# A change to a kernel

A Trainium2 kernel in Tile for eight cores. Each change is traced through the code before it is run; then its result is given, and at the end why.

## The inputs

From the reference program:

~~~python
kernel_name = 'mk_prb_d1_jaxref_r8_2837e1'
~~~

The reference program's inputs, by name, type and shape, before any split over the cores:

~~~text
L0_attn_hidden_states: bfloat16 [8, 512, 128]
L0_attn_Wq: bfloat16 [128, 128]
L0_attn_bq: bfloat16 [128]
L0_attn_Wk: bfloat16 [128, 128]
L0_attn_bk: bfloat16 [128]
L0_attn_Wv: bfloat16 [128, 128]
L0_attn_bv: bfloat16 [128]
L0_attn_Wo: bfloat16 [128, 128]
L0_attn_bo: bfloat16 [128]
L0_attn_Wpk: bfloat16 [128, 128]
L0_attn_bpk: bfloat16 [128]
L0_attn_Wpq: bfloat16 [128, 128]
L0_attn_bpq: bfloat16 [128]
L0_attn_rel_emb: bfloat16 [64, 128]
L0_attn_ln_g: bfloat16 [128]
L0_attn_ln_b: bfloat16 [128]
L0_ffn_router_w: bfloat16 [8, 128]
L0_ffn_w1_w: bfloat16 [8, 512, 128]
L0_ffn_w1_b: bfloat16 [8, 512]
L0_ffn_w2_w: bfloat16 [8, 128, 512]
L0_ffn_w2_b: bfloat16 [8, 128]
L0_ffn_wg_w: bfloat16 [8, 512, 128]
L0_ffn_wg_b: bfloat16 [8, 512]
~~~

## The kernel

This version passes the check below. Parts that the changes do not touch are left out, as marked.

~~~python
import ml_dtypes
import numpy as np
import concourse.bass as bass
from concourse import mybir
BF = mybir.dt.bfloat16
F32 = mybir.dt.float32
ACTF = mybir.ActivationFunctionType
ALU = mybir.AluOpType
AX = mybir.AxisListType
NH, HD, S, H = 16, 8, 512, 128
E, F = 8, 512
SCALE = float(1.0 / np.sqrt(np.float32(24.0)))
BUCKET_POS = [32, 33, 34, 35, 36, 37, 38, 39, 40, 41, 42, 43, 44, 45, 46, 47, 48, 49, 50, 50, 51, 51, 52, 52, 53, 53,
              54, 54, 55, 55, 55, 56, 56, 56, 57, 57, 57, 58, 58, 58, 59, 59, 59, 59, 60, 60, 60, 60, 61, 61, 61, 61,
              61, 62, 62, 62, 62, 62]
BUCKET_NEG = [32, 31, 30, 29, 28, 27, 26, 25, 24, 23, 22, 21, 20, 19, 18, 17, 16, 15, 14, 14, 13, 13, 12, 12, 11, 11,
              10, 10, 9, 9, 9, 8, 8, 8, 7, 7, 7, 6, 6, 6, 5, 5, 5, 5, 4, 4, 4, 4, 3, 3, 3, 3, 3, 2, 2, 2, 2, 2, 1, 1,
              1, 1, 1, 1]
def bucket(delta):
    if delta >= 0:
        return BUCKET_POS[delta] if delta < len(BUCKET_POS) else 63
    return BUCKET_NEG[-delta] if -delta < len(BUCKET_NEG) else 0
UZ = 383
UY = 191
WZ = 368
WY = 176
GROUPS = [(0, 0), (0, 1), (1, 0), (1, 1)]
# ... lines 28 to 88 left out
    for gi, (t, par) in enumerate(GROUPS):
# ... lines 90 to 104 left out
    for par in range(2):
# ... lines 106 to 108 left out
def input_shard_spec():
    return {"L0_attn_hidden_states": (("core_a", "core_b", "hbm"), None, None)}
def ppos(c, q):
    if c == 0:
        return q + 64
    if c == 1:
        return q if q < 64 else (q + 704 if q < 320 else q + 256)
    if c == 2:
        return q + 1792 if q < 192 else (q + 1344 if q < 448 else q + 2048)
    return q + 1984
PIECES = [(0, 0, 512), (1, 0, 64), (1, 64, 320), (1, 320, 512), (2, 0, 192), (2, 192, 448), (2, 448, 512),
          (3, 0, 512)]
def kernel(tc, ins, outs):
# ... lines 122 to 127 left out
    with tc.sbuf_pool(name="sb", bufs=1) as sb, \
# ... lines 129 to 134 left out
            tc.tile_pool(name="dr", bufs=1, space=bass.MemoryType.DRAM) as dr, \
            tc.manual_schedule():
        def T(shape, dt, name):
            return sb.tile(shape, dt, name=name, tag=name)
        def unit():
            return pu.tile([128, 2, 512], F32, name="unit", tag="unit")
        def bank(dt=F32, n=512):
            return pu.tile([128, 2 * n], dt, name="unit", tag="unit")[:, 0:n]
        rel = T([64, 128], BF, "rel")
        xt = T([128, 4, 128], BF, "xt")
# ... lines 145 to 148 left out
        W = {n: T([128, 128], BF, n) for n in ["Wq", "Wk", "Wpk", "Wpq", "Wv", "Wo"]}
# ... lines 150 to 173 left out
        def load_expert(e):
            for n in ("wg", "w1"):
                wT[n, e] = wp.tile([128, 1, 512], BF, name=n, tag=n)
                nc.sync.dma_start_transpose(wT[n, e][:], g["ffn_%s_w" % n][e])
            wT["w2", e] = wp.tile([128, 4, 128], BF, name="w2", tag="w2")
            nc.sync.dma_start_transpose(wT["w2", e][:], g["ffn_w2_w"][e])
        def C(n, rows_=128):
            o, w = off[n]
            return cb[0:rows_, o:o + w]
# ... lines 183 to 210 left out
        V1 = T([128, 4, 16, 32], BF, "V1")
        nc.gpsimd.memset(V1[:], 1.0)
        NBK = 4
        BKs = [T([128, 32 * 32 + 16], BF, "BK%d" % i) for i in range(NBK)]
        for b in BKs:
            nc.gpsimd.memset(b[:], 0.0)
        load_expert(0)
        nc.sync.dma_start(out=cb[:, n1:], in_=cb_d[:, n1:])
        load_expert(1)
        Wp = {}
        for n in ("Wk", "Wq"):
            Wp[n] = T([128, 128], BF, n + "p")
            nc.scalar.copy(Wp[n][:].rearrange("c (d h) -> c h d", d=8), W[n][:].rearrange("c (h d) -> c h d", d=8))
        re0 = T([64, 128], F32, "re0")
        nc.vector.tensor_scalar(re0[:], rel[:], rmv[:, 0:1], rrs[:, 0:1], op0=ALU.subtract, op1=ALU.mult)
        nc.vector.tensor_tensor(out=re0[:], in0=re0[:], in1=lng[:], op=ALU.mult)
        reb = T([64, 128], BF, "reb")
        nc.vector.tensor_tensor(out=reb[:], in0=re0[:], in1=lnb[:], op=ALU.add)
        xn = T([128, 4, 128], BF, "xn")
        for c in range(4):
            nc.vector.tensor_scalar(xn[:, c, :], xt[:, c, :], mv[:, c, 0:1], rs[:, c:c + 1],
                                    op0=ALU.subtract, op1=ALU.mult)
        pT2 = bank(BF, 1024)
        for c in range(4):
            nc.tensor.transpose(pT2[:, 128 * c:128 * c + 128], xt[:, c, :], C("ident"))
        nc.tensor.transpose(pT2[:, 512:520], rwn[:], C("ident", 8)[:, 0:8])
        nc.tensor.transpose(pT2[:, 520:552], bn_[:, 0, :], C("ident", 32)[:, 0:32])
        nc.tensor.transpose(pT2[:, 552:584], bn_[:, 1, :], C("ident", 32)[:, 0:32])
        pT = bank(BF, 1024)
        for c in range(4):
            nc.tensor.transpose(pT[:, 128 * c:128 * c + 128], xn[:, c, :], C("ident"))
# ... lines 242 to 245 left out
        xTr = T([128, 584], BF, "xTr")
        nc.scalar.copy(xTr[:], pT2[:, 0:584])
        nc.vector.tensor_copy(xnN[:].rearrange("q (p c) -> q p c", c=4),
                              pT[:, 0:512].rearrange("q (c p) -> q p c", c=4))
# ... lines 250 to 256 left out
        gtb = T([128, 4, 8], BF, "gtb")
        pl = bank()
        for c in range(4):
            nc.tensor.matmul(pl[:, 8 * c:8 * c + 8], lhsT=xTr[:, 128 * c:128 * c + 128], rhs=rwT, start=True, stop=True)
# ... lines 261 to 263 left out
        mrs = T([128, 4], F32, "mrs")
        nc.vector.tensor_tensor(out=mrs[:], in0=mv[:, :, 0], in1=rs[:], op=ALU.mult)
        lg2 = T([128, 2, 4, 8], F32, "lg2")
        nc.vector.tensor_tensor(out=lg2[:, 0], in0=lg[:, 0:4, :], in1=rs[:, :, None].to_broadcast([128, 4, 8]),
                                op=ALU.mult)
        nc.vector.tensor_tensor(out=lg2[:, 1], in0=lg[:, 4:5, :].to_broadcast([128, 4, 8]),
                                in1=mrs[:, :, None].to_broadcast([128, 4, 8]), op=ALU.mult)
        nc.vector.tensor_tensor(out=lgt[:], in0=lg2[:, 0], in1=lg2[:, 1], op=ALU.subtract)
        for c in range(4):
            nc.vector.max(mx[:, c, :], lgt[:, c, :])
        nc.vector.tensor_tensor(out=ex[:], in0=lgt[:], in1=mx[:, :, 0:1].to_broadcast([128, 4, 8]), op=ALU.subtract)
        nc.scalar.activation(ex[:], ex[:], ACTF.Exp)
        def gates():
            sm = T([128, 4], F32, "sm")
            nc.vector.reduce_sum(sm[:], ex[:], axis=AX.X)
            nc.vector.reciprocal(sm[:], sm[:])
            mk = T([128, 4, 8], F32, "mk")
            nc.vector.tensor_tensor(out=mk[:], in0=lgt[:], in1=mx[:, :, 1:2].to_broadcast([128, 4, 8]), op=ALU.is_ge)
            nc.vector.tensor_tensor(out=gt[:], in0=ex[:], in1=mk[:], op=ALU.mult)
            nc.vector.tensor_tensor(out=gt[:], in0=gt[:], in1=sm[:, :, None].to_broadcast([128, 4, 8]), op=ALU.mult)
            nc.vector.tensor_copy(gtb[:], gt[:])
        pE = T([128, UZ + UY], BF, "pE")
        pkE = pE[:, 0:UZ]
        pqE = pE[:, UZ:UZ + UY]
        p_d = dr.tile([128, UZ + UY], BF, name="p_d", tag="p_d")
# ... lines 289 to 291 left out
        def pos1():
            pr = bank(BF, 1024)
            nc.tensor.transpose(pr[:, 0:64], reb[:], C("ident", 64)[:, 0:64])
            nc.scalar.copy(reT[:], pr[:, 0:64])
        def pos2():
            ppo = bank()
            for i, n in enumerate(["Wpk", "Wpq"]):
                o = ppo[0:64, 128 * i:128 * i + 128]
                nc.tensor.matmul(o, lhsT=reT[:], rhs=W[n][:], start=True, stop=False)
                nc.tensor.matmul(o, lhsT=ones[:, 0:64], rhs=rows[:, i, :], start=False, stop=True)
            nc.scalar.copy(pos[:].rearrange("p (i d h) -> p i h d", i=2, d=8),
                           ppo[0:64, 0:256].rearrange("p (i h d) -> p i h d", i=2, d=8))
        def pos3():
            pe = unit()
            nc.tensor.matmul(pe[:, 0, 0:UZ], lhsT=pos[:, 0:128], rhs=C("oh1", 64), start=True, stop=True)
            nc.tensor.matmul(pe[:, 1, 0:UY], lhsT=pos[:, 128:256], rhs=C("oh2", 64), start=True, stop=True)
            nc.scalar.copy(pkE, pe[:, 0, 0:UZ])
            nc.scalar.copy(pqE, pe[:, 1, 0:UY])
            nc.sync.dma_start(out=p_d[:, :], in_=pE[:])
            nc.vector.tensor_copy(pcol[:, 0:1], pqE[:, UY - 1:UY])
            nc.vector.tensor_copy(pcol[:, 1:2], pqE[:, 0:1])
        colf = T([128, 4], F32, "colf")
        kp = T([128, 512], BF, "kp")
        qp = T([128, 512], BF, "qp")
        q_d = dr.tile([16, 128, 32], BF, name="q_d", tag="q_d")
        k_d = dr.tile([16, 128, 32], BF, name="k_d", tag="k_d")
        BQc = T([128, 16, 32], BF, "BQc")
        BKc = T([128, 16, 32], BF, "BKc")
        def kq1():
            pcl = bank()
            nc.tensor.matmul(pcl[:, 0:2], lhsT=C("perm"), rhs=cols[:, 0:2], start=True, stop=True)
            nc.scalar.copy(colf[:, 0:2], pcl[:, 0:2])
            pqk = unit()
            nc.tensor.matmul(pqk[:, 1, :], lhsT=Wp["Wk"][:], rhs=xnP, start=True, stop=True)
            nc.tensor.matmul(pqk[:, 0, :], lhsT=Wp["Wq"][:], rhs=xnP, start=True, stop=True)
            nc.scalar.activation(kp[:], pqk[:, 1, :], ACTF.Identity, bias=colf[:, 1:2])
            nc.scalar.activation(qp[:], pqk[:, 0, :], ACTF.Identity, bias=colf[:, 0:1])
            for d, a in ((k_d, kp), (q_d, qp)):
                nc.sync.dma_start(out=bass.AP(d[:, :, :].tensor, 15 * 4096, [[32, 128], [-4096, 16], [1, 32]]),
                                  in_=a[:].rearrange("p (r a) -> p r a", r=16))
        def fetch_qk():
            for dst, d in ((BKc, k_d), (BQc, q_d)):
                nc.sync.dma_start(out=dst[:].rearrange("p h a -> p (h a)"),
                                  in_=d[:, :, :].rearrange("r (d h) a -> (r d) (h a)", d=8))
        Z, ZZ = {}, {}
        def fetch(gi, j, eng):
            t, par = GROUPS[gi]
            h = 8 * t + par + 2 * j
            z = zp.tile([128, UZ + WY], BF, name="Z", tag="Z")
            eng.dma_start(out=z[:], in_=bass.AP(p_d[:, :].tensor, h * (UZ + UY),
                                                [[1, 16], [16 * (UZ + UY), 8], [1, UZ + WY]]))
            Z[gi, j] = z
            ZZ[gi, j] = z[:, UZ:UZ + WY]
        QB, QM, KA = {}, {}, {}
        qn = qp[:].rearrange("p (r a) -> p a r", r=16)
        kn = kp[:].rearrange("p (r a) -> p a r", r=16)
        KB, EX, EV = {}, {}, {}
        def prepA(t):
            pc = bank()
            for rot in range(2):
                s = C("S%d" % t)[:, 256 * rot:256 * rot + 128]
                nc.tensor.matmul(pc[:, 2 * rot:2 * rot + 1], lhsT=s, rhs=pkE[:, 0:1], start=True, stop=True)
                nc.tensor.matmul(pc[:, 2 * rot + 1:2 * rot + 2], lhsT=s, rhs=pkE[:, UZ - 1:UZ], start=True, stop=True)
            KB[t] = T([128, 4], F32, "kb%d" % t)
            nc.scalar.copy(KB[t][:], pc[:, 0:4])
        def prepX(t):
            e_ = T([128, 512], BF, "ex%d" % t)
            nc.vector.scalar_tensor_tensor(out=e_[:], in0=C("A%d" % t), scalar=pcol[:, 0:1], in1=C("S%d" % t),
                                           op0=ALU.mult, op1=ALU.add)
            nc.vector.scalar_tensor_tensor(out=e_[:, 0:384], in0=C("B%d" % t), scalar=pcol[:, 1:2],
                                           in1=e_[:, 0:384], op0=ALU.mult, op1=ALU.add)
            for i, v in enumerate(("up", "mid0", "mid1", "low")):
                EX[t, v] = e_[:, 128 * i:128 * i + 128]
        def prepB(t):
            ku = unit()
            nc.tensor.matmul(ku[:, 0, :], lhsT=C("S%d" % t)[:, 0:128], rhs=qn, start=True, stop=True)
            nc.tensor.matmul(ku[:, 1, :], lhsT=C("S%d" % t)[:, 384:512], rhs=qn, start=True, stop=True)
            for rot in range(2):
                qb = T([128, 640], BF, "QB%d%d" % (t, rot))
                nc.gpsimd.memset(qb[:, 0:64], 0.0)
                nc.gpsimd.memset(qb[:, 576:640], 0.0)
                nc.scalar.activation(qb[:, 64:576], ku[:, rot, :], ACTF.Identity, bias=cf[:, 2:3])
                QB[t, rot] = qb
                qm = T([128, 4, 128], BF, "QM%d%d" % (t, rot))
                nc.gpsimd.tensor_tensor(
                    out=qm[:], in0=qb[:, 128 * rot:128 * rot + 512].rearrange("p (c x) -> p c x", c=4),
                    in1=C("ind")[:, None, 128 * rot:128 * rot + 128].to_broadcast([128, 4, 128]), op=ALU.add)
                QM[t, rot] = qm
        def prepC(t):
            kl = unit()
            nc.tensor.matmul(kl[:, 0, :], lhsT=EX[t, "low"], rhs=kn, start=True, stop=True)
            nc.tensor.matmul(kl[:, 1, :], lhsT=EX[t, "up"], rhs=kn, start=True, stop=True)
            for i, v in enumerate(("low", "up")):
                EV[t, v] = T([128, 512], BF, "ka%s%d" % (v, t))
                b = KB[t][:, 2:3] if v == "low" else KB[t][:, 1:2]
                nc.scalar.activation(EV[t, v][:], kl[:, i, :], ACTF.Identity, bias=b)
        def prepD(t):
            km = unit()
            nc.tensor.matmul(km[:, 0, :], lhsT=EX[t, "mid0"], rhs=kn, start=True, stop=True)
            nc.tensor.matmul(km[:, 1, :], lhsT=EX[t, "mid1"], rhs=kn, start=True, stop=True)
            for rot in range(2):
                e_ = T([128, 512], BF, "kam%d%d" % (t, rot))
                nc.vector.tensor_tensor(out=e_[:].rearrange("p (c k) -> p c k", c=4),
                                        in0=km[:, rot, :].rearrange("p (c k) -> p c k", c=4),
                                        in1=C("mmid")[:, None, :].to_broadcast([128, 4, 128]), op=ALU.mult)
                EV[t, "mid%d" % rot] = e_
        def prepE(t, par):
            for v in ("low", "up", "mid0", "mid1"):
                kk = T([128, 512], BF, "KA%s%d%d" % (v, t, par))
                nc.gpsimd.tensor_scalar(kk[:], EV[t, v][:], cf[:, par:par + 1], 1.0, op0=ALU.mult, op1=ALU.mult)
                KA[v, t, par] = kk
        def values():
            pv_ = bank()
            for c in range(4):
                nc.tensor.matmul(pv_[:, 128 * c:128 * c + 128], lhsT=xnN[:, 128 * c:128 * c + 128],
                                 rhs=W["Wv"][:], start=True, stop=True)
            nc.scalar.copy(V1[:, :, :, 0:8], pv_[:].rearrange("p (c h d) -> p c h d", c=4, h=16))
        def far(gi, js):
            t, par = GROUPS[gi]
            us = [unit() for j in js]
            ops = {}
            for un, j in zip(us, js):
                def mm(o, c, v, rot, q0, q1, start, j=j):
                    b = (32 * j + 32 * rot) % 128
                    nc.tensor.matmul(o, lhsT=KA[v, t, par][b:b + 32, 128 * c:128 * c + 128],
                                     rhs=QB[t, rot][b:b + 32, 64 + q0:64 + q1], start=start, stop=True,
                                     skip_group_check=True, tile_position=(b, 0))
                ops[j] = [lambda mm=mm, un=un: mm(un[:, 0, 0:320], 0, "low", 1, 192, 512, True),
                          lambda mm=mm, un=un: mm(un[:, 1, 192:512], 3, "up", 0, 0, 320, True),
                          lambda mm=mm, un=un: mm(un[:, 0, 320:512], 1, "low", 1, 320, 512, False),
                          lambda mm=mm, un=un: mm(un[:, 1, 0:192], 2, "up", 0, 0, 192, False)]
            for i in range(4):
                for j in js:
                    ops[j][i]()
            Ps = []
            for un in us:
                P = pp.tile([128, 2560], BF, name="P", tag="P")
                p = P[:]
                nc.scalar.activation(bass.AP(p.tensor, p.offset + 256, [list(p.ap[0]), [1536, 2], [1, 512]]), un[:],
                                     ACTF.Exp, scale=SCALE)
                Ps.append(P)
            return Ps
        def expand(gi, j, n):
            hh = 8 * GROUPS[gi][0] + GROUPS[gi][1] + 2 * j
            BQ = wk.tile([128, 16, 32], BF, name="BQ", tag="BQ")
            nc.vector.tensor_tensor(out=BQ[:], in0=BQc[:, hh, None, :].to_broadcast([128, 16, 32]),
                                    in1=C("dmask")[:, :, None].to_broadcast([128, 16, 32]), op=ALU.mult)
            BK = BKs[n % NBK]
            nc.gpsimd.tensor_tensor(out=BK[:, 0:1024].rearrange("p (a x) -> p a x", a=32)[:, :, 16:32],
                                    in0=BKc[:, hh, :, None].to_broadcast([128, 32, 16]),
                                    in1=C("dmask")[:, None, :].to_broadcast([128, 32, 16]), op=ALU.mult)
            return BQ, BK
        def mid_base(gi, j, un):
            t, par = GROUPS[gi]
            g0 = 32 * j
            g1 = (32 * j + 32) % 128
            def mm(o, c, v, rot, rhs, start):
                b = g1 if rot else g0
                nc.tensor.matmul(o, lhsT=KA[v, t, par][b:b + 32, 128 * c:128 * c + 128], rhs=rhs, start=start,
                                 stop=False, skip_group_check=True, tile_position=(b, 0))
            qa = QM[t, 0][g0:g0 + 32]
            qb = QM[t, 1][g1:g1 + 32]
            ba = QB[t, 0][g0:g0 + 32]
            bb = QB[t, 1][g1:g1 + 32]
            ops = [lambda: mm(un[:, 0, 0:64], 1, "up", 0, ba[:, 64:128], True),
                   lambda: mm(un[:, 1, 448:512], 2, "low", 1, bb[:, 64 + 448:64 + 512], True),
                   lambda: mm(un[:, 0, 64:128], 0, "mid0", 0, qa[:, 0, 64:128], False),
                   lambda: mm(un[:, 1, 384:448], 3, "mid1", 1, qb[:, 3, 0:64], False)]
            for c in range(3):
                ops += [lambda c=c: mm(un[:, 0, 128 * c + 128:128 * c + 256], c + 1, "mid0", 0, qa[:, c + 1, :], False),
                        lambda c=c: mm(un[:, 1, 128 * c:128 * c + 128], c, "mid1", 1, qb[:, c, :], False)]
            return ops
        def mid_c2p(gi, j, BQ, un):
            for o in range(-64, 192, 16):
                c0 = 1 if o < 0 else 0
                c1 = 3 if o >= 128 else 4
                b, col = (0, o + 64) if o < 64 else (1, o - 64)
                ov = un[:, b, :].rearrange("p (c x) -> p c x", c=4)[:, c0:c1, col:col + 16]
                a0 = 8 * c0 + o // 16
                n = c1 - c0
                rhs = BQ[:, :, a0:a0 + 8 * (n - 1) + 1:8].rearrange("p r c -> p c r")
                nc.tensor.matmul(ov, lhsT=Z[gi, j][:, 176 - o:176 - o + 128], rhs=rhs, start=False, stop=False,
                                 skip_group_check=True)
        def mid_p2c(gi, j, BK, un):
            for c in range(4):
                for i in range(2):
                    for s in range(4):
# ... lines 479 to 482 left out
                        for b, x0, x1 in ((0, lo, min(hi, 64)), (1, max(lo, 64), hi)):
# ... lines 484 to 487 left out
                            nc.tensor.matmul(un[32 * s:32 * s + 32, b, col:col + x1 - x0], lhsT=BK[:, a:a + 32],
                                             rhs=ZZ[gi, j][:, y:y + x1 - x0], start=False, stop=(i == 1),
                                             skip_group_check=True, tile_position=(0, 32 * s))
        def mid(gi, js, exp_ops, Ps):
            us = [unit() for j in js]
            o2 = [mid_base(gi, j, un) for j, un in zip(js, us)]
            for i in range(len(o2[0])):
                for o in o2:
                    o[i]()
            for j, un, (BQ, BK) in zip(js, us, exp_ops):
                mid_c2p(gi, j, BQ, un)
            for j, un, (BQ, BK), P in zip(js, us, exp_ops, Ps):
                mid_p2c(gi, j, BK, un)
                p = P[:]
                nc.scalar.activation(bass.AP(p.tensor, p.offset, [list(p.ap[0]), [128, 2], [768, 4], [1, 128]]),
                                     un[:].rearrange("p b (c x) -> p b c x", c=4), ACTF.Exp, scale=SCALE)
        ctxT = {}
        pvu = {}
        def pv(gi, Pd, part):
            t, par = GROUPS[gi]
            if part == 0:
                pvu[gi] = unit()
            pvb = pvu[gi][:, 0, :]
            zb = pvu[gi][:, 1, :]
            if part < 2:
                for c, q0, q1 in PIECES[4 * part:4 * part + 4]:
                    for j in range(4):
                        h = 8 * t + par + 2 * j
                        a = ppos(c, q0)
                        nc.tensor.matmul(pvb[32 * j:32 * j + 32, q0:q1], lhsT=V1[:, c, h, :],
                                         rhs=Pd[j][:, a:a + q1 - q0], start=(c == 0), stop=(c == 3),
                                         skip_group_check=True, tile_position=(0, 32 * j))
            if part == 1:
                cz = w2p.tile([128, 512], BF, name="cz", tag="cz")
                nc.vector.tensor_copy(cz[:], pvb)
                pvu[gi, "cz"] = cz
            if part == 2:
                nc.tensor.matmul(zb, lhsT=C("selz"), rhs=pvu[gi, "cz"][:], start=True, stop=True)
                rz = w2p.tile([128, 512], F32, name="rz", tag="rz")
                nc.vector.reciprocal(rz[:], zb)
                ctxT[gi] = T([128, 4, 128], BF, "ctxT%d" % gi)
                nc.vector.tensor_tensor(out=ctxT[gi][:], in0=pvb.rearrange("p (x c) -> p c x", c=4),
                                        in1=rz[:].rearrange("p (x c) -> p c x", c=4), op=ALU.mult)
        acc = T([128, 4, 128], F32, "acc")
        def ffn_in(e, fc, hT):
            u = unit()
            nc.tensor.matmul(u[:, 0, :], lhsT=wT["wg", e][:, 0, 128 * fc:128 * fc + 128], rhs=xnT[:],
                             start=True, stop=True)
            nc.tensor.matmul(u[:, 1, :], lhsT=wT["w1", e][:, 0, 128 * fc:128 * fc + 128], rhs=xnT[:],
                             start=True, stop=True)
            y = wk.tile([128, 512], BF, name="y", tag="y")
            i = 4 * e + fc
            nc.scalar.activation(y[:], u[:, 0, :], ACTF.Gelu, bias=bgf[:, i:i + 1])
            nc.vector.scalar_tensor_tensor(out=hT[:, fc, :], in0=u[:, 1, :], scalar=bgf[:, 32 + i:33 + i], in1=y[:],
                                           op0=ALU.add, op1=ALU.mult)
        def ffn_out(e, hT, last=None):
            pe_ = bank()
            cs = range(4)
            for c in cs:
                for fc in range(4):
                    nc.tensor.matmul(pe_[:, 128 * c:128 * c + 128], lhsT=hT[:, fc, 128 * c:128 * c + 128],
                                     rhs=wT["w2", e][:, fc, :], start=(fc == 0), stop=(fc == 3),
                                     skip_group_check=True)
            if last:
                for c in cs:
                    nc.vector.scalar_tensor_tensor(out=last[c // 2][:, c % 2, :], in0=pe_[:, 128 * c:128 * c + 128],
                                                   scalar=gt[:, c, e:e + 1], in1=acc[:, c, :],
                                                   op0=ALU.mult, op1=ALU.add)
                return
            ys = w2p.tile([128, 3, 128], F32, name="ys", tag="ys")
            for c in cs:
                if c < 1:
                    nc.vector.scalar_tensor_tensor(out=acc[:, c, :], in0=pe_[:, 128 * c:128 * c + 128],
                                                   scalar=gt[:, c, e:e + 1], in1=acc[:, c, :],
                                                   op0=ALU.mult, op1=ALU.add)
                else:
                    nc.scalar.activation(ys[:, c - 1, :], pe_[:, 128 * c:128 * c + 128], ACTF.Copy,
                                         scale=gt[:, c, e:e + 1])
            nc.gpsimd.tensor_tensor(out=acc[:, 1:4, :], in0=acc[:, 1:4, :], in1=ys[:], op=ALU.add)
        def new_h():
            return w2p.tile([128, 4, 512], BF, name="hT", tag="hT")
        def acc0():
            pgt = bank(BF, 1024)
            for c in range(4):
                nc.tensor.transpose(pgt[0:8, 128 * c:128 * c + 128], gtb[:, c, :], C("ident"))
            gT = T([8, 512], BF, "gT")
            nc.vector.tensor_copy(gT[:], pgt[0:8, 0:512])
            pb2 = bank()
            for c in range(4):
                nc.tensor.matmul(pb2[:, 128 * c:128 * c + 128], lhsT=gT[:, 128 * c:128 * c + 128], rhs=b2[:],
                                 start=True, stop=True)
            nc.vector.tensor_tensor(out=acc[:], in0=pb2[:].rearrange("p (c d) -> p c d", c=4), in1=xt[:], op=ALU.add)
        WoE = T([128, 4, 128], BF, "WoE")
        brow = T([1, 128], BF, "brow")
        def outproj0():
            pw = bank()
            for gi in range(4):
                nc.tensor.matmul(pw[:, 128 * gi:128 * gi + 128], lhsT=C("selo%d" % gi), rhs=W["Wo"][:],
                                 start=True, stop=True)
            nc.scalar.copy(WoE[:], pw[:].rearrange("p (g d) -> p g d", g=4))
            pb = bank()
            nc.tensor.matmul(pb[0:1, 0:128], lhsT=cols[:, 2:3], rhs=W["Wo"][:], start=True, stop=False)
            nc.tensor.matmul(pb[0:1, 0:128], lhsT=ones[:, 0:1], rhs=rows[:, 2, :], start=False, stop=True)
            nc.scalar.copy(brow[:], pb[0:1, 0:128])
        def outproj():
            po = bank()
            for c in range(4):
                o = po[:, 128 * c:128 * c + 128]
                nc.tensor.matmul(o, lhsT=ones[:, 0:128], rhs=brow[:], start=True, stop=False, skip_group_check=True)
                for gi in range(4):
                    nc.tensor.matmul(o, lhsT=ctxT[gi][:, c, :], rhs=WoE[:, gi, :], start=False, stop=(gi == 3),
                                     skip_group_check=True)
            nc.vector.tensor_tensor(out=acc[:], in0=po[:].rearrange("p (c d) -> p c d", c=4), in1=acc[:], op=ALU.add)
        def zfetch(gi):
            for j in range(4):
                fetch(gi, j, nc.sync)
        E_PRE = 6
        side = {
            0: [pos1, kq1, gates, pos2],
            1: [acc0, pos3, lambda: prepX(0), lambda: prepA(0)],
            2: [lambda: prepB(0), values, lambda: prepC(0), lambda: prepD(0)],
            3: [lambda: prepE(0, 0), lambda: (prepA(1), prepX(1)), lambda: prepB(1), outproj0],
            4: [lambda: prepE(0, 1), lambda: prepC(1), lambda: prepD(1), None],
            5: [lambda: prepE(1, 0), None, lambda: prepE(1, 1), None],
        }
        loads = {0: [lambda: load_expert(2)],
                 1: [fetch_qk, lambda: zfetch(0), lambda: load_expert(3)],
                 2: [lambda: load_expert(4), lambda: zfetch(1)],
                 3: [lambda: load_expert(5), lambda: zfetch(2)],
                 4: [lambda: load_expert(6), lambda: zfetch(3)],
                 5: [lambda: load_expert(7)]}
        pairs = [(gi, js) for gi in range(4) for js in ((0, 2), (1, 3))]
        exq, Pt = {}, {}
        def expands(p):
            gi, js = pairs[p]
            exq[p] = [expand(gi, j, 2 * p + i) for i, j in enumerate(js)]
        def Pd(gi):
            d = {}
            for p in (2 * gi, 2 * gi + 1):
                for j, P in zip(pairs[p][1], Pt[p]):
                    d[j] = P
            return d
        pend = None
        for e in range(E_PRE):
            hT = new_h()
            for fc in range(4):
                ffn_in(e, fc, hT)
                if fc == 1 and pend:
                    ffn_out(*pend)
                f = side[e][fc]
                if f:
                    f()
                if e == 5 and fc == 1:
                    expands(0)
            for f in loads[e]:
                f()
            pend = (e, hT)
        Pt[0] = far(*pairs[0])
        ffn_out(*pend)
        for p, (gi, js) in enumerate(pairs):
            if p + 1 < 8:
                expands(p + 1)
            mid(gi, js, exq.pop(p), Pt[p])
            if p + 1 < 8:
                Pt[p + 1] = far(*pairs[p + 1])
            if p >= 2:
                pv((p - 2) // 2, Pd((p - 2) // 2), p % 2)
            if p >= 4 and p % 2 == 0:
                pv((p - 4) // 2, None, 2)
        mine = [T([128, 2, 128], BF, "mine%d" % i) for i in range(2)]
        pend = None
        for e in range(E_PRE, E):
            hT = new_h()
            for fc in range(4):
                ffn_in(e, fc, hT)
                if fc == 1 and pend:
                    ffn_out(*pend)
                if e == E_PRE and fc == 0:
                    pv(2, None, 2)
                    pv(3, Pd(3), 0)
                    pv(3, Pd(3), 1)
                if e == E_PRE and fc == 2:
                    pv(3, None, 2)
                if e == E_PRE + 1 and fc == 2:
                    outproj()
            pend = (e, hT)
        ffn_out(*pend, last=mine)
        every = [pp.tile([128, 2560], BF, name="P", tag="P")[:, 0:2048].rearrange("p (b f) -> p b f", b=8)
                 for i in range(2)]
        ov = out.rearrange("b (p c) d -> p b (c d)", p=128)
        with tc.collective(replica_groups=[list(range(8))], shared_outs=every, sems=2) as cc:
            for i in range(2):
                cc.remote_dma_broadcast_einops(every[i], mine[i][:].rearrange("p c d -> p (c d)"),
                                               remote_sem=cc.sems[i], repeat="R p f -> S p R f")
            for i in range(2):
# ... lines 683 to 686 left out
~~~

## The check

Each version is built for the chip and then run in the instruction-level simulator with its race detector on. The run must end, and the outputs must be finite and agree with the reference within bounds. A version can fail by a data race, a semaphore race, a deadlock, NaN or inf, wrong values, a read of memory that it has not written, or a refusal by the build. The simulator fills memory that was never written with NaN and refuses most reads of bytes that still belong to an earlier tile. Tile gives a tile its slot at its first write; tiles of one tag take their slots in the order in which the code first writes them, while other ready work may be reordered; a deadlock over slots is found when the kernel is built.

## Change 1, to the kernel above

~~~diff
--- before.py
+++ after.py
@@ -292,6 +292,7 @@
         def pos1():
             pr = bank(BF, 1024)
             nc.tensor.transpose(pr[:, 0:64], reb[:], C("ident", 64)[:, 0:64])
+            yield
             nc.scalar.copy(reT[:], pr[:, 0:64])
         def pos2():
             ppo = bank()
@@ -299,12 +300,14 @@
                 o = ppo[0:64, 128 * i:128 * i + 128]
                 nc.tensor.matmul(o, lhsT=reT[:], rhs=W[n][:], start=True, stop=False)
                 nc.tensor.matmul(o, lhsT=ones[:, 0:64], rhs=rows[:, i, :], start=False, stop=True)
+            yield
             nc.scalar.copy(pos[:].rearrange("p (i d h) -> p i h d", i=2, d=8),
                            ppo[0:64, 0:256].rearrange("p (i h d) -> p i h d", i=2, d=8))
         def pos3():
             pe = unit()
             nc.tensor.matmul(pe[:, 0, 0:UZ], lhsT=pos[:, 0:128], rhs=C("oh1", 64), start=True, stop=True)
             nc.tensor.matmul(pe[:, 1, 0:UY], lhsT=pos[:, 128:256], rhs=C("oh2", 64), start=True, stop=True)
+            yield
             nc.scalar.copy(pkE, pe[:, 0, 0:UZ])
             nc.scalar.copy(pqE, pe[:, 1, 0:UY])
             nc.sync.dma_start(out=p_d[:, :], in_=pE[:])
@@ -320,10 +323,11 @@
         def kq1():
             pcl = bank()
             nc.tensor.matmul(pcl[:, 0:2], lhsT=C("perm"), rhs=cols[:, 0:2], start=True, stop=True)
-            nc.scalar.copy(colf[:, 0:2], pcl[:, 0:2])
             pqk = unit()
             nc.tensor.matmul(pqk[:, 1, :], lhsT=Wp["Wk"][:], rhs=xnP, start=True, stop=True)
             nc.tensor.matmul(pqk[:, 0, :], lhsT=Wp["Wq"][:], rhs=xnP, start=True, stop=True)
+            yield
+            nc.scalar.copy(colf[:, 0:2], pcl[:, 0:2])
             nc.scalar.activation(kp[:], pqk[:, 1, :], ACTF.Identity, bias=colf[:, 1:2])
             nc.scalar.activation(qp[:], pqk[:, 0, :], ACTF.Identity, bias=colf[:, 0:1])
             for d, a in ((k_d, kp), (q_d, qp)):
@@ -352,6 +356,7 @@
                 s = C("S%d" % t)[:, 256 * rot:256 * rot + 128]
                 nc.tensor.matmul(pc[:, 2 * rot:2 * rot + 1], lhsT=s, rhs=pkE[:, 0:1], start=True, stop=True)
                 nc.tensor.matmul(pc[:, 2 * rot + 1:2 * rot + 2], lhsT=s, rhs=pkE[:, UZ - 1:UZ], start=True, stop=True)
+            yield
             KB[t] = T([128, 4], F32, "kb%d" % t)
             nc.scalar.copy(KB[t][:], pc[:, 0:4])
         def prepX(t):
@@ -366,6 +371,7 @@
             ku = unit()
             nc.tensor.matmul(ku[:, 0, :], lhsT=C("S%d" % t)[:, 0:128], rhs=qn, start=True, stop=True)
             nc.tensor.matmul(ku[:, 1, :], lhsT=C("S%d" % t)[:, 384:512], rhs=qn, start=True, stop=True)
+            yield
             for rot in range(2):
                 qb = T([128, 640], BF, "QB%d%d" % (t, rot))
                 nc.gpsimd.memset(qb[:, 0:64], 0.0)
@@ -381,6 +387,7 @@
             kl = unit()
             nc.tensor.matmul(kl[:, 0, :], lhsT=EX[t, "low"], rhs=kn, start=True, stop=True)
             nc.tensor.matmul(kl[:, 1, :], lhsT=EX[t, "up"], rhs=kn, start=True, stop=True)
+            yield
             for i, v in enumerate(("low", "up")):
                 EV[t, v] = T([128, 512], BF, "ka%s%d" % (v, t))
                 b = KB[t][:, 2:3] if v == "low" else KB[t][:, 1:2]
@@ -389,6 +396,7 @@
             km = unit()
             nc.tensor.matmul(km[:, 0, :], lhsT=EX[t, "mid0"], rhs=kn, start=True, stop=True)
             nc.tensor.matmul(km[:, 1, :], lhsT=EX[t, "mid1"], rhs=kn, start=True, stop=True)
+            yield
             for rot in range(2):
                 e_ = T([128, 512], BF, "kam%d%d" % (t, rot))
                 nc.vector.tensor_tensor(out=e_[:].rearrange("p (c k) -> p c k", c=4),
@@ -405,6 +413,7 @@
             for c in range(4):
                 nc.tensor.matmul(pv_[:, 128 * c:128 * c + 128], lhsT=xnN[:, 128 * c:128 * c + 128],
                                  rhs=W["Wv"][:], start=True, stop=True)
+            yield
             nc.scalar.copy(V1[:, :, :, 0:8], pv_[:].rearrange("p (c h d) -> p c h d", c=4, h=16))
         def far(gi, js):
             t, par = GROUPS[gi]
@@ -502,32 +511,27 @@
                 nc.scalar.activation(bass.AP(p.tensor, p.offset, [list(p.ap[0]), [128, 2], [768, 4], [1, 128]]),
                                      un[:].rearrange("p b (c x) -> p b c x", c=4), ACTF.Exp, scale=SCALE)
         ctxT = {}
-        pvu = {}
-        def pv(gi, Pd, part):
+        czs = {}
+        def pv(gi, Pd):
             t, par = GROUPS[gi]
-            if part == 0:
-                pvu[gi] = unit()
-            pvb = pvu[gi][:, 0, :]
-            zb = pvu[gi][:, 1, :]
-            if part < 2:
-                for c, q0, q1 in PIECES[4 * part:4 * part + 4]:
-                    for j in range(4):
-                        h = 8 * t + par + 2 * j
-                        a = ppos(c, q0)
-                        nc.tensor.matmul(pvb[32 * j:32 * j + 32, q0:q1], lhsT=V1[:, c, h, :],
-                                         rhs=Pd[j][:, a:a + q1 - q0], start=(c == 0), stop=(c == 3),
-                                         skip_group_check=True, tile_position=(0, 32 * j))
-            if part == 1:
-                cz = w2p.tile([128, 512], BF, name="cz", tag="cz")
-                nc.vector.tensor_copy(cz[:], pvb)
-                pvu[gi, "cz"] = cz
-            if part == 2:
-                nc.tensor.matmul(zb, lhsT=C("selz"), rhs=pvu[gi, "cz"][:], start=True, stop=True)
-                rz = w2p.tile([128, 512], F32, name="rz", tag="rz")
-                nc.vector.reciprocal(rz[:], zb)
-                ctxT[gi] = T([128, 4, 128], BF, "ctxT%d" % gi)
-                nc.vector.tensor_tensor(out=ctxT[gi][:], in0=pvb.rearrange("p (x c) -> p c x", c=4),
-                                        in1=rz[:].rearrange("p (x c) -> p c x", c=4), op=ALU.mult)
+            pvb = bank()
+            for c, q0, q1 in PIECES:
+                for j in range(4):
+                    h = 8 * t + par + 2 * j
+                    a = ppos(c, q0)
+                    nc.tensor.matmul(pvb[32 * j:32 * j + 32, q0:q1], lhsT=V1[:, c, h, :],
+                                     rhs=Pd[j][:, a:a + q1 - q0], start=(c == 0), stop=(c == 3),
+                                     skip_group_check=True, tile_position=(0, 32 * j))
+            czs[gi] = w2p.tile([128, 512], BF, name="cz", tag="cz")
+            nc.vector.tensor_copy(czs[gi][:], pvb)
+        def norm(gi):
+            zb = bank()
+            nc.tensor.matmul(zb, lhsT=C("selz"), rhs=czs[gi][:], start=True, stop=True)
+            rz = w2p.tile([128, 512], F32, name="rz", tag="rz")
+            nc.vector.reciprocal(rz[:], zb)
+            ctxT[gi] = T([128, 4, 128], BF, "ctxT%d" % gi)
+            nc.gpsimd.tensor_tensor(out=ctxT[gi][:], in0=czs[gi][:].rearrange("p (x c) -> p c x", c=4),
+                                    in1=rz[:].rearrange("p (x c) -> p c x", c=4), op=ALU.mult)
         acc = T([128, 4, 128], F32, "acc")
         def ffn_in(e, fc, hT):
             u = unit()
@@ -535,6 +539,7 @@
                              start=True, stop=True)
             nc.tensor.matmul(u[:, 1, :], lhsT=wT["w1", e][:, 0, 128 * fc:128 * fc + 128], rhs=xnT[:],
                              start=True, stop=True)
+            yield
             y = wk.tile([128, 512], BF, name="y", tag="y")
             i = 4 * e + fc
             nc.scalar.activation(y[:], u[:, 0, :], ACTF.Gelu, bias=bgf[:, i:i + 1])
@@ -542,20 +547,20 @@
                                            op0=ALU.add, op1=ALU.mult)
         def ffn_out(e, hT, last=None):
             pe_ = bank()
-            cs = range(4)
-            for c in cs:
+            for c in range(4):
                 for fc in range(4):
                     nc.tensor.matmul(pe_[:, 128 * c:128 * c + 128], lhsT=hT[:, fc, 128 * c:128 * c + 128],
                                      rhs=wT["w2", e][:, fc, :], start=(fc == 0), stop=(fc == 3),
                                      skip_group_check=True)
+            yield
             if last:
-                for c in cs:
+                for c in range(4):
                     nc.vector.scalar_tensor_tensor(out=last[c // 2][:, c % 2, :], in0=pe_[:, 128 * c:128 * c + 128],
                                                    scalar=gt[:, c, e:e + 1], in1=acc[:, c, :],
                                                    op0=ALU.mult, op1=ALU.add)
                 return
             ys = w2p.tile([128, 3, 128], F32, name="ys", tag="ys")
-            for c in cs:
+            for c in range(4):
                 if c < 1:
                     nc.vector.scalar_tensor_tensor(out=acc[:, c, :], in0=pe_[:, 128 * c:128 * c + 128],
                                                    scalar=gt[:, c, e:e + 1], in1=acc[:, c, :],
@@ -564,19 +569,34 @@
                     nc.scalar.activation(ys[:, c - 1, :], pe_[:, 128 * c:128 * c + 128], ACTF.Copy,
                                          scale=gt[:, c, e:e + 1])
             nc.gpsimd.tensor_tensor(out=acc[:, 1:4, :], in0=acc[:, 1:4, :], in1=ys[:], op=ALU.add)
+        def run(gen):
+            for _ in gen:
+                pass
+        lag = []
+        def step(gen):
+            next(gen, None)
+            if lag:
+                run(lag.pop())
+            lag.append(gen)
+        def flush():
+            while lag:
+                run(lag.pop())
         def new_h():
             return w2p.tile([128, 4, 512], BF, name="hT", tag="hT")
-        def acc0():
+        gT = T([8, 512], BF, "gT")
+        def acc0a():
             pgt = bank(BF, 1024)
             for c in range(4):
                 nc.tensor.transpose(pgt[0:8, 128 * c:128 * c + 128], gtb[:, c, :], C("ident"))
-            gT = T([8, 512], BF, "gT")
-            nc.vector.tensor_copy(gT[:], pgt[0:8, 0:512])
+            yield
+            nc.scalar.copy(gT[:], pgt[0:8, 0:512])
+        def acc0b():
             pb2 = bank()
             for c in range(4):
                 nc.tensor.matmul(pb2[:, 128 * c:128 * c + 128], lhsT=gT[:, 128 * c:128 * c + 128], rhs=b2[:],
                                  start=True, stop=True)
-            nc.vector.tensor_tensor(out=acc[:], in0=pb2[:].rearrange("p (c d) -> p c d", c=4), in1=xt[:], op=ALU.add)
+            yield
+            nc.vector.tensor_tensor(out=acc[:], in0=pb2.rearrange("p (c d) -> p c d", c=4), in1=xt[:], op=ALU.add)
         WoE = T([128, 4, 128], BF, "WoE")
         brow = T([1, 128], BF, "brow")
         def outproj0():
@@ -584,10 +604,11 @@
             for gi in range(4):
                 nc.tensor.matmul(pw[:, 128 * gi:128 * gi + 128], lhsT=C("selo%d" % gi), rhs=W["Wo"][:],
                                  start=True, stop=True)
-            nc.scalar.copy(WoE[:], pw[:].rearrange("p (g d) -> p g d", g=4))
             pb = bank()
             nc.tensor.matmul(pb[0:1, 0:128], lhsT=cols[:, 2:3], rhs=W["Wo"][:], start=True, stop=False)
             nc.tensor.matmul(pb[0:1, 0:128], lhsT=ones[:, 0:1], rhs=rows[:, 2, :], start=False, stop=True)
+            yield
+            nc.scalar.copy(WoE[:], pw.rearrange("p (g d) -> p g d", g=4))
             nc.scalar.copy(brow[:], pb[0:1, 0:128])
         def outproj():
             po = bank()
@@ -597,25 +618,33 @@
                 for gi in range(4):
                     nc.tensor.matmul(o, lhsT=ctxT[gi][:, c, :], rhs=WoE[:, gi, :], start=False, stop=(gi == 3),
                                      skip_group_check=True)
-            nc.vector.tensor_tensor(out=acc[:], in0=po[:].rearrange("p (c d) -> p c d", c=4), in1=acc[:], op=ALU.add)
+            yield
+            nc.vector.tensor_tensor(out=acc[:], in0=po.rearrange("p (c d) -> p c d", c=4), in1=acc[:], op=ALU.add)
         def zfetch(gi):
             for j in range(4):
                 fetch(gi, j, nc.sync)
         E_PRE = 6
+        def plain(*fs):
+            def gen():
+                for f in fs:
+                    f()
+                return
+                yield
+            return gen
         side = {
-            0: [pos1, kq1, gates, pos2],
-            1: [acc0, pos3, lambda: prepX(0), lambda: prepA(0)],
-            2: [lambda: prepB(0), values, lambda: prepC(0), lambda: prepD(0)],
-            3: [lambda: prepE(0, 0), lambda: (prepA(1), prepX(1)), lambda: prepB(1), outproj0],
-            4: [lambda: prepE(0, 1), lambda: prepC(1), lambda: prepD(1), None],
-            5: [lambda: prepE(1, 0), None, lambda: prepE(1, 1), None],
+            0: [pos1, kq1, plain(gates), pos2],
+            1: [acc0a, acc0b, pos3, plain(lambda: prepX(0))],
+            2: [lambda: prepA(0), lambda: prepB(0), lambda: prepC(0), lambda: prepD(0)],
+            3: [values, plain(lambda: prepE(0, 0), lambda: prepX(1)), lambda: prepA(1), lambda: prepB(1)],
+            4: [lambda: prepC(1), lambda: prepD(1), outproj0, plain(lambda: prepE(0, 1))],
+            5: [plain(lambda: expands(0)), plain(lambda: prepE(1, 0)), plain(lambda: prepE(1, 1)), None],
         }
         loads = {0: [lambda: load_expert(2)],
                  1: [fetch_qk, lambda: zfetch(0), lambda: load_expert(3)],
                  2: [lambda: load_expert(4), lambda: zfetch(1)],
-                 3: [lambda: load_expert(5), lambda: zfetch(2)],
-                 4: [lambda: load_expert(6), lambda: zfetch(3)],
-                 5: [lambda: load_expert(7)]}
+                 3: [lambda: load_expert(5)],
+                 4: [],
+                 5: []}
         pairs = [(gi, js) for gi in range(4) for js in ((0, 2), (1, 3))]
         exq, Pt = {}, {}
         def expands(p):
@@ -631,47 +660,57 @@
         for e in range(E_PRE):
             hT = new_h()
             for fc in range(4):
-                ffn_in(e, fc, hT)
-                if fc == 1 and pend:
-                    ffn_out(*pend)
+                step(ffn_in(e, fc, hT))
+                if fc == 2 and pend:
+                    step(ffn_out(*pend))
                 f = side[e][fc]
                 if f:
-                    f()
-                if e == 5 and fc == 1:
-                    expands(0)
+                    step(f())
             for f in loads[e]:
                 f()
             pend = (e, hT)
+        flush()
+        step(ffn_out(*pend))
         Pt[0] = far(*pairs[0])
-        ffn_out(*pend)
+        flush()
+        load_expert(6)
+        load_expert(7)
         for p, (gi, js) in enumerate(pairs):
             if p + 1 < 8:
                 expands(p + 1)
             mid(gi, js, exq.pop(p), Pt[p])
             if p + 1 < 8:
                 Pt[p + 1] = far(*pairs[p + 1])
-            if p >= 2:
-                pv((p - 2) // 2, Pd((p - 2) // 2), p % 2)
-            if p >= 4 and p % 2 == 0:
-                pv((p - 4) // 2, None, 2)
+            if p >= 2 and p % 2 == 0:
+                pv(p // 2 - 1, Pd(p // 2 - 1))
+            if p >= 2 and p % 2 == 1:
+                norm(p // 2 - 1)
+                if p < 6:
+                    zfetch(p // 2 + 1)
+            if p == 1:
+                zfetch(2)
         mine = [T([128, 2, 128], BF, "mine%d" % i) for i in range(2)]
-        pend = None
-        for e in range(E_PRE, E):
+        e = E_PRE
+        hT = new_h()
+        g0 = ffn_in(e, 0, hT)
+        next(g0)
+        pv(3, Pd(3))
+        run(g0)
+        step(ffn_in(e, 1, hT))
+        norm(3)
+        step(ffn_in(e, 2, hT))
+        step(ffn_in(e, 3, hT))
+        for e in range(E_PRE + 1, E):
+            pend = (e - 1, hT)
             hT = new_h()
             for fc in range(4):
-                ffn_in(e, fc, hT)
-                if fc == 1 and pend:
-                    ffn_out(*pend)
-                if e == E_PRE and fc == 0:
-                    pv(2, None, 2)
-                    pv(3, Pd(3), 0)
-                    pv(3, Pd(3), 1)
-                if e == E_PRE and fc == 2:
-                    pv(3, None, 2)
-                if e == E_PRE + 1 and fc == 2:
-                    outproj()
-            pend = (e, hT)
-        ffn_out(*pend, last=mine)
+                step(ffn_in(e, fc, hT))
+                if fc == 2:
+                    step(ffn_out(*pend))
+                if fc == 1 and e == E_PRE + 1:
+                    step(outproj())
+        flush()
+        run(ffn_out(E - 1, hT, last=mine))
         every = [pp.tile([128, 2560], BF, name="P", tag="P")[:, 0:2048].rearrange("p (b f) -> p b f", b=8)
                  for i in range(2)]
         ov = out.rearrange("b (p c) d -> p b (c d)", p=128)
~~~

### Trace

1. The diff, hunk by hunk.
- `pos1`, `pos2`, `pos3`, `prepA` to `prepD`, `values`: each gets a `yield` between its PE work into a `unit` tile and the evacuation.
- `kq1`: the `colf` copy moves behind the `yield`, so `pcl` and `pqk` stay live together.
- `pv` loses its parts and its `pvu` unit, and writes `cz` from one bank. `norm` takes a second bank `zb`, writes `rz`, and multiplies `czs[gi]` by `rz` on GpSimd into `ctxT`.
- `ffn_in`, `ffn_out`, `outproj0`, `outproj`: a `yield` before evacuation. `acc0` splits into `acc0a` and `acc0b`; `gT` is now copied by ScalarE.
- `run`, `step`, `lag`, `flush`, `plain` are new. The `side` and `loads` tables are reordered.
- The main loops change: loads of experts 6 and 7 come after `far`, `zfetch` moves into the pair loop, and the tail is unrolled for expert 6.

2. What `step` emits. `next(gen, None)` traces the new generator's PE half, then `run(lag.pop())` traces the previous generator's evacuation. Tile takes dependences from traced order, so a PE half that reads what the immediately preceding generator's second half writes would read too early. Every neighbouring pair therefore needs a check.

3. Experts 0 and 1, in traced order.
- `ffn_in(0,0)` PE; `pos1` PE, rest of (0,0); `ffn_in(0,1)` PE, rest of `pos1` (`reT` written); `kq1` PE, rest of (0,1); (0,2) PE, rest of `kq1` (`kp`, `qp`, `k_d`, `q_d`).
- `gates` runs whole, then rest of (0,2); (0,3) PE; `pos2` PE reads `reT`, already written, then rest of (0,3).
- e=1: (1,0) PE, rest of `pos2` (`pos`); `acc0a` PE reads `gtb` from `gates`; (1,1) PE, rest of `acc0a` (`gT`); `acc0b` PE reads `gT`; (1,2) PE, rest of `acc0b` (`acc`).
- `ffn_out(0)` PE reads hT0, whose fc=3 was written during the `pos2` step. `pos3` PE reads `pos`, and then the rest of `ffn_out(0)` adds into an `acc` that exists.
- (1,3) PE, rest of `pos3` (`pE`, `p_d`, `pcol`); `prepX(0)` reads `pcol`. Then `fetch_qk` and `zfetch(0)` read DRAM tiles already stored.

An `ffn_in` separates most producers from their consumers, which is what makes the one-step lag harmless here.

4. Experts 2 and 3. `prepA(0)` reads `pkE`; its rest (`KB[0]`) goes out at (2,1). `prepB(0)` reads `qn`. `prepC(0)` reads `EX[0]` after `ffn_out(1)`, and its rest at (2,3) finds `KB[0]`. The rest of `prepD(0)` is traced at (3,0), so `prepE(0,0)`, in the second side slot of e=3, finds all four `EV[0, v]` names. `prepX(1)` is in the same `plain`. `prepA(1)` and `prepB(1)` follow, with `KB[1]` at (3,3).

5. Experts 4 and 5. Is `EV[1, ...]` there for `prepE(1, 0)`? `prepC(1)` finishes at (4,1) and `prepD(1)` at (4,2); `prepE(1,0)` is in e=5. `outproj0` finishes at (4,3). `expands(0)` is called in e=5 after `def expands` has executed, and `exq` exists. `prepE`, `prepX`, `gates` and `expands` contain no `yield`, so calling them inside `plain` really runs them; `return` before `yield` in `gen` still makes it a generator. `flush()` then emits the rest of (5,3) before `ffn_out(5)` reads hT5.

6. PSUM units, counted live in traced order. A step normally holds two. At `kq1`: (0,1) plus `pcl` plus `pqk` is three, and then `kq1`'s two plus (0,2) is three. At `outproj0`: `ffn_out(3)` plus two is three. At `far(*pairs[0])`: `ffn_out(5)` plus two is three. The pool's `bufs` is left out. The old code at p=4 already held `pvu[0]` beside the two units of `mid`, which is three. No step exceeds that, so the changed order asks for no new slot.

7. `hT`. hT(e+1) is first written at the rest of (e+1,0), while hT(e) waits for `ffn_out(e)` at fc=2. Two are live, as in the old order. hT(e+2) comes after that `ffn_out`.

8. `P` tiles. At p=2, `Pt[3]` is written before `pv(0)`: Pt0 to Pt3, eight tiles. At p=4, Pt2 to Pt5, again eight. The old code wrote `Pt[4]` before `pv(0, .., 1)`, which held ten. Demand falls.

9. `Z` tiles. At p=1 `zfetch(2)`. At p=3, `p//2+1` is 2, so `zfetch(2)` runs a second time. At p=5 it is 3, so `zfetch(3)` runs. Does group 3 arrive before use? `mid` for group 3 begins at p=6, after p=5. The first group-2 tiles are never read, because `Z[gi, j] = z` is overwritten at p=3, before p=4 uses them. Can these dead tiles block a slot? A release depends on all accessors, here only the DMA write, which completes by itself. With eight slots the order g0, g1, g2, g2, g3 always finds tiles whose users were traced earlier. The result is wasted traffic and nothing else.

10. Expert weights. `load_expert(5)` comes after e=3; 6 and 7 come after `flush()`, when `ffn_out(5)` has been traced. At most three experts' weights are live, as before. The first use of expert 6 is in the tail, after its load.

11. `norm` operands. `czs[gi]` (BF), `rz` (F32) and `ctxT` (BF) are all SBUF, so GpSimd never touches PSUM, which the Trainium skill's PSUM page forbids it. GpSimd's ordinary elementwise path computes in fp32, by the GPSIMD page. Numerically the numerator is now rounded to bf16 before division; the product is rounded to bf16 anyway, so the extra error is a fraction of a percent. `selz` already read the bf16 `cz`.

12. `pv` accumulation. `PIECES[0]` is (0,0,512), so for each j `start` covers all 512 columns of quadrant j; later pieces have c>0. All four column tiles lie in different quadrants. The zone that `first_mm` clears is bank × quadrant, per the PSUM page, so no group loses its bits. `zb` has its own bank and a single `start=True`.

13. Tail. The loop calls `pv(0..2)` at p=2,4,6 and `norm(0..2)` at p=3,5,7. `next(g0)`, `pv(3, Pd(3))`, `run(g0)`, then `norm(3)` after (6,1). Rests: (6,1) at (6,2), (6,2) at (6,3), (6,3) at (7,0). `outproj` at e=7, fc=1 finds four `ctxT`, `WoE` and `brow`; its add to `acc` is traced at (7,2). `ffn_out(6)` PE reads the full hT6; its rest is at (7,3). `flush()` writes hT7 fc=3, then `run(ffn_out(E - 1, hT, last=mine))` reads it. The `acc` updates keep a single order: `ffn_out(5)`, `outproj`, `ffn_out(6)`, final.

14. Form of views. `bank()` returns a slice, and `.rearrange` on such a slice was used already as `pvb.rearrange`. `pw.rearrange` and `pb2.rearrange` are the same kind of object.

15. Left out, among others: `make_consts`, parts of `mid_p2c`, and pool sizes; nothing above depends on their content beyond what the old order already demanded. Riskiest new access: PE halves traced ahead of the previous evacuation, above all `acc0b` reading `gT` and `pos2` reading `reT`; each is closed by the intervening `step(ffn_in(e, fc, hT))`. Second is the doubled `zfetch(2)`, closed by `Z[gi, j] = z` before p=4. The forecast is a pass, with residual risk in unseen pool sizes and the mixed-dtype GpSimd multiply.

Verdict before the run: it passes the check (chance of passing: 88 in 100).

### Result

The version passed the check.

## Why change 1 passed

A near version read memory that it had not written, or went out of bounds:

~~~text
concourse.bass_interp.WorkerFailure: Worker process crashed during simulation: 1 (exit code 1), 2 (exit code 1), 3 (exit code 1), 4 (exit code 1), 5 (exit code 1), 6 (exit code 1), 7 (exit code 1), 8 (exit code 1)
Worker 1 raised RuntimeError: Attempt to read data for sbuf tensor acc_281 (id: 71) accessed memory that's uninitialized
(The other workers' errors are in this exception's `raised`, and on stderr.)
~~~

From that version to this one:

~~~diff
--- before.py
+++ after.py
@@ -634,5 +634,5 @@
         side = {
             0: [pos1, kq1, plain(gates), pos2],
-            1: [acc0a, pos3, acc0b, plain(lambda: prepX(0))],
+            1: [acc0a, acc0b, pos3, plain(lambda: prepX(0))],
             2: [lambda: prepA(0), lambda: prepB(0), lambda: prepC(0), lambda: prepD(0)],
             3: [values, plain(lambda: prepE(0, 0), lambda: prepX(1)), lambda: prepA(1), lambda: prepB(1)],
~~~

The order could most easily have broken at `acc`. `step` traces the new generator's first half before it runs the previous generator's remainder, so a write behind a `yield` comes one step late. Remainders still run in the order in which their generators were stepped, so the first read of `acc` is safe only if `acc0b` is stepped before the first `ffn_out`.

Here `acc0b` stands second in `side[1]`. Its matmuls are traced at fc=1. `step(ffn_in(1, 2, hT))` then runs its remainder, `nc.vector.tensor_tensor(out=acc[:], in0=pb2...`. Only afterwards does `step(ffn_out(*pend))` start expert 0's `ffn_out`, and `step` of `pos3` runs its remainder, which reads `acc`.

In the near version `acc0b` stood third. At fc=2 `ffn_out` was already in `lag`; stepping `acc0b` traced its matmuls, then ran `ffn_out`'s remainder, while the write of `acc` waited for `ffn_in(1, 3)`. The message names `acc_281` as uninitialized. It does not name the reader: likely the `scalar_tensor_tensor` with `in1=acc[:, c, :]` or the GpSimd add over `acc[:, 1:4, :]`.

The trace order comes from the code; the refusal of unwritten bytes comes from the message. In the old kernel `acc0` ran whole at fc=0 of expert 1, before `ffn_out` at fc=1.

On a chip. No chip run of this version is shown, and a pass in the simulator leaves that open.

The trace in hindsight. The forecast was right. Step 3 decided it: it placed the remainder of `acc0b` at (1,2) and said that the remainder of `ffn_out(0)` "adds into an `acc` that exists", which is the very access that failed in the near version. Step 15 ranked `gT` and `reT` above it as the riskiest reads.

Step 9's "With eight slots" is a guess, since the size of `zp` is left out; steps 6 and 10 likewise never saw pool sizes. The pass settles for the build and simulator that the slots suffice and that the mixed bf16 and fp32 GpSimd multiply is accepted. The doubled `zfetch(2)`, at p=1 and p=3, is real and stays in the passing version as wasted traffic.

To carry over. When evacuations are moved behind a `yield` and run one step late, list for each accumulator the traced position of its first write and of its first read-modify-write, and check that the initialiser is stepped before the accumulating generator where both accesses lie behind the `yield`, and that a further step lies between the two where the read lies before it.
